# A change to a kernel

A Trainium2 kernel in raw Bass. Each change is traced through the code before it is run; then its result is given, and at the end why.

## The inputs

From the reference program:

~~~python
kernel_name = 'mk_conv_attn_hybrid_d2_conv_nchw128_r2_171883'
~~~

The reference program's inputs, by name, type and shape:

~~~text
x: float32 [4, 64, 32, 32]
L0_conv_wq: float32 [32, 64]
L0_conv_wk: float32 [32, 64]
L0_conv_wv: float32 [32, 64]
L0_conv_wo: float32 [64, 32]
L1_attn_Wq: float32 [64, 512]
L1_attn_Wk: float32 [64, 512]
L1_attn_Wv: float32 [64, 512]
L1_attn_Wo: float32 [512, 64]
L1_ffn_W: float32 [64, 64]
L1_ffn_V: float32 [64, 64]
L1_ffn_gamma: float32 [64]
L1_ffn_beta: float32 [64]
~~~

## The kernel

This version passes the check below. Parts that the changes do not touch are left out, as marked.

~~~python
import concourse.bass as bass
from concourse import mybir
from contextlib import ExitStack
B, C, N = 4, 64, 1024
MC = 32
H, D = 8, 64
P = 128
NT = N // P
CW = 512
NC = N // CW
TPC = CW // P
HEADS = B * H
PO = C + 1
CONV_ITEMS, ATTN_ITEMS = NT * NC, 9
PAIRS = H // 2
UNITS = B + B * PAIRS
ITEMS = B * CONV_ITEMS + B * H * ATTN_ITEMS
HALVES = B * NC + B * H * NC
ST_RING, MX_RING, P_RING, E_RING, Q_RING = 3, 2, 10, 10, 3
LAG = 6
# ... lines 21 to 27 stand in the diff
NEG = -1e30
ATTN_RUNS = [
    [(0, 0, 4, 0)],
    [(1, 1, 3, 0), (3, 3, 1, 3)],
# ... lines 32 to 41 left out
ATTN_MAXES = [
# ... lines 43 to 68 left out
LN1_PACE = (1, 4)
LN1_APPLY_SLOT = (27, 92, 148, 220)
KEY_SLOTS = ((35, 37), (100, 104), (154, 158), (226, 230))
MATRIX_SLOTS = (0, 2, 16, 18)
# ... lines 73 to 79 stand in the diff
    return i // CONV_ITEMS if i < CONV_ITEMS * B else B + (i - CONV_ITEMS * B) // (2 * ATTN_ITEMS)
def batch_of(v):
    return v if v < B else (v - B) // PAIRS
def runs_of(i):
    n = i - first_slot(unit_of(i))
    return [(n % NT, n // NT * TPC, TPC, 0)] if unit_of(i) < B else ATTN_RUNS[n // 2]
# ... lines 86 to 102 left out
def half_of(v, c, r):
    return v * NC + c if v < B else B * NC + (v - B) * 2 * NC + 2 * c + r
CLOSED_BY = [(v, c, 0, first_slot(v) + NT * (c + 1) - 1) for v in range(B) for c in range(NC)] \
    + [(v, c, r, first_slot(v) + 2 * ATTN_ITEM_OF_HALF[c] + r) for v in range(B, UNITS) for c in range(NC)
# ... lines 107 to 112 left out
PREPS = sorted((g, v, k) for v in range(UNITS) for k, g in enumerate(prep_slots(v)))
AUXES = sorted(
    [(-40, 0, "conv_matrix", 0)]
    + [(g, 0, "max_transpose_half", c) for c, g in enumerate(CONV_MAXT_SLOTS_0)]
    + [(first_slot(v) + (CONV_MAXT_SLOT if v < B else ATTN_MAXT_SLOT), 0, "max_transpose", v)
       for v in range(1, UNITS)]
    + [(first_slot(v) + s, 1, "project", 4 * v + k) for v in range(B)
       for k, s in enumerate({0: PROJECT_SLOTS_0, 1: PROJECT_SLOTS_1}.get(v, PROJECT_SLOTS))]
    + [(first_slot(v) + (CONV_VALUES_SLOT if v else CONV_VALUES_SLOT_0), 1, "conv_values", v) for v in range(B)]
    + [(first_slot(v) + s, 1, "queries", 2 * v + c) for v in range(B, UNITS)
       for c, s in enumerate(QUERY_SLOTS_1 if v == B else QUERY_SLOTS)]
    + [(first_slot(v) + s, 1, "values", 2 * v + c) for v in range(B, UNITS)
       for c, s in enumerate(ATTN_VALUES_SLOTS)]
    + [(g, 2, "matrix", k) for k, g in enumerate(MATRIX_SLOTS)]
# ... lines 127 to 133 stand in the diff
    while m < len(PREPS):
        n = 1 if PREPS[m][1] < B else 2
        if PREPS[m][0] == g:
            found.append(tuple(range(m, m + n)))
        m += n
    return found
def auxes_at(g):
    return [m for m, step in enumerate(AUXES) if step[0] == g]
# ... lines 142 to 147 left out
def rows(r):
    return slice(r * C, (r + 1) * C)
def build(nc, x_cm, x_tm, conv_w, conv_vo, attn_w, ffn, gb, const, out):
    f32, f16, bf16, i32 = mybir.dt.float32, mybir.dt.float16, mybir.dt.bfloat16, mybir.dt.int32
    ALU, ACT, AX = mybir.AluOpType, mybir.ActivationFunctionType, mybir.AxisListType.X
    SCALE = float(D) ** -0.5
    ctx = ExitStack()
    with ctx:
        def sb(name, shape, dt=f32):
            return ctx.enter_context(nc.sbuf_tensor(name, shape, dt))
        def sem(name):
            return ctx.enter_context(nc.semaphore(name))
        xc = sb("x_channels", [P, B * N])
        x16 = sb("x_split", [P, B * N], f16)
        tok = sb("tokens", [P, NT * B * C])
# ... lines 163 to 170 left out
        ffn_w = sb("ffn_weights", [P, 2, P])
        gbt = sb("gamma_beta", [P, 2])
        cst = sb("constants", [P, CONST_COLS])
# ... lines 174 to 195 left out
        scaled = sb("scaled_outputs", [P, NC, TPC, C])
        rden = sb("reciprocal_denominators", [P, NC, TPC])
# ... lines 198 to 200 left out
        mrow0 = [sb(f"first_minus_max_rows{i}", [TPC, P], f16) for i in range(2)]
# ... lines 202 to 208 left out
        mv = sb("ln3_mean_var", [P, NT * B, 2])
        rstd = sb("ln3_rstd", [P, NT * B])
        var_eps = sb("ln3_var_eps", [P, NT * B])
        nwt = sb("ln3_newton_scratch", [P, NT * B])
        xd = sb("ln_centred", [P, NT, C])
# ... lines 214 to 222 stand in the diff
        probs_flat = e32[:].rearrange("p r c -> p (r c)")
# ... lines 224 to 230 stand in the diff
        act_table = sb("function_of_a_constant", [P, 1])
        flag = sb("not_solved", [1, 2], i32)
        zseq = sb("seq_pre_activation", [P, 2])
        diff = x16[:].bitcast(f32)
# ... lines 235 to 246 stand in the diff
        s_tok = sem("tokens_loaded")
        s_w = sem("attn_weights_loaded")
        s_cst = sem("constants_loaded")
        s_ffn = sem("ffn_loaded")
# ... lines 251 to 259 left out
        s_aux_used = sem("aux_used")
# ... lines 261 to 268 left out
        s_scaled = sem("outputs_scaled")
        s_added = sem("outputs_added")
# ... lines 271 to 275 left out
        s_l3 = sem("ln3_ready")
        s_l3t = sem("ln3_third_batch_ready")
        s_tr = sem("ln3_transposes_in_psum")
        s_trc = sem("ln3_transposes_copied")
        s_t2 = sem("token_transposes_in_psum")
        s_t2c = sem("token_transposes_copied")
# ... lines 282 to 290 left out
        s_y = sem("sweep_chunks")
# ... lines 292 to 298 left out
        s_out = sem("out_added")
# ... lines 300 to 304 left out
        def chunk(y, k):
            return y[:, k // 2, 1 + (k % 2) * CW:1 + (k % 2 + 1) * CW]
        def of_heads(t, r):
            return t[:].rearrange("p (g r c) -> p g r c", r=2, g=H // 2)[:, :, r, :]
        def aux_by_pair():
            return AUX[:, 0:H // 2 * C].rearrange("p (g c) -> p g c", c=C)
        def link(ins):
            CHAIN[0] += 1
            ins.then_inc(s_chain, 1)
            nc.vector.wait_ge(s_chain, CHAIN[0])
        tok3 = tok[:].rearrange("p (t m) -> p t m", t=NT)
        mv4 = mv[:].rearrange("p (t b) s -> p t b s", b=B)
        def pe_split_product(o, stationary, moving):
            nc.tensor.matmul(o, stationary[0], moving[0], start=True, stop=False)
            return nc.tensor.matmul(o, stationary[1], moving[1], start=False, stop=True)
        def pe_conv_prep(m):
            _, v, k = PREPS[m]
            if m >= MX_RING:
                nc.tensor.wait_ge(s_prep_used, m - MX_RING + 1)
            o, q = MX[m % MX_RING], q_hi[v % Q_RING]
            if k == 0:
                nc.tensor.wait_ge(s_aux_used, AUX_OF["project", 4 * v + 3] + 1)
# ... lines 327 to 329 left out
        def pe_max_masks(m):
            _, v, k = PREPS[m]
            nc.tensor.wait_ge(s_prep_used, m + 2 - MX_RING)
            for r in range(2):
                opened = False
                for t, j0, tiles, at in ATTN_MAXES[k // 2][0]:
                    if j0 + tiles - 1 == t:
                        end = (at + tiles) * P
                        nc.tensor.matmul(MX[(m + r) % MX_RING][:, end - P:end], identbf[:], masks[:, 1, :],
                                         start=not opened, stop=False, skip_group_check=True)
                        opened = True
        def pe_maxes(m):
            _, v, k = PREPS[m]
            b, q = batch_of(v), q_hi[v % Q_RING]
            if k == 0:
                nc.tensor.wait_ge(s_aux_used, AUX_OF["queries", 2 * v + 1] + 1)
# ... lines 346 to 395 left out
        def pe_values(i):
# ... lines 397 to 399 left out
            if n == 0:
                nc.tensor.wait_ge(s_aux_used, values_ready(v))
# ... lines 402 to 405 left out
            for item, (j, t0, tiles, at) in value_runs(i):
                for k in range(tiles):
                    c, t = (t0 + k) // TPC, (t0 + k) % TPC
                    half = half_of(v, c, r)
                    opens = half not in OPENED
                    if opens:
                        OPENED.add(half)
                        if half >= 2:
                            nc.tensor.wait_ge(s_scaled, half - 1)
                    cols, dst = slice((at + k) * P, (at + k + 1) * P), OT[half % 2][:, t * PO:t * PO + PO]
                    if whole(item):
                        ins = nc.tensor.matmul(dst, e32[:, item % E_RING, cols], v32[v % 2][:, j, r, :],
                                               start=opens, stop=True, skip_group_check=True)
                        continue
                    hi, lo = p_hi[:, item % P_RING, cols], p_lo[:, item % P_RING, cols]
                    nc.tensor.matmul(dst, hi, v_hi[v % 2][:, j, r, :], start=opens, stop=False,
                                     skip_group_check=True)
                    nc.tensor.matmul(dst[:, 0:C], hi, v_lo[v % 2][:, j, r, :], start=False, stop=False,
                                     skip_group_check=True)
# ... lines 425 to 435 stand in the diff
            if m:
                nc.tensor.wait_ge(s_aux_used, m)
            if what == "conv_matrix":
                nc.tensor.wait_ge(s_cvo, 16)
                ins = nc.tensor.matmul(AUX[:, 0:C], cvo[:, 0:P], cvo[:, P:P + C], start=True, stop=True)
            elif what == "max_transpose_half":
                nc.tensor.wait_ge(s_rowmax, k + 1)
                ins = nc.tensor.transpose(AUX[0:TPC, 0:P], m8[0][:, k * TPC:(k + 1) * TPC],
                                          cst[:, K_IDENT:K_IDENT + P])
            elif what == "project":
# ... lines 446 to 448 left out
                cols = slice(j // 2 * P, (j // 2 + 1) * P)
                x = x16[:, v * N + j % 2 * CW:v * N + (j % 2 + 1) * CW]
                ins = pe_split_product(AUX[:], (cw_hi[:, cols], cw_lo[:, cols]), (x, x))
            elif what == "max_transpose":
                nc.tensor.wait_ge(s_rowmax, k + 2)
                tiles = NT if k < B else 2 * NT
                ins = nc.tensor.transpose(AUX[0:tiles, 0:P], m8[k % 2][:, 0:tiles], cst[:, K_IDENT:K_IDENT + P])
            elif what == "conv_values":
                for j in range(NT):
                    x = x16[:, k * N + j * P:k * N + (j + 1) * P]
                    ins = pe_split_product(AUX[:, j * C:(j + 1) * C], (x, x), (wov_hi[:], wov_lo[:]))
            elif what == "queries":
# ... lines 461 to 464 left out
                if v == B and c == 0:
                    nc.tensor.wait_ge(s_aux_used, AUX_OF["matrix", 3] + 1)
                x = xs[:, b * N + c * CW:b * N + (c + 1) * CW]
                ins = pe_split_product(AUX[:], (a_hi[:, g * P:(g + 1) * P], a_lo[:, g * P:(g + 1) * P]), (x, x))
            elif what == "values":
# ... lines 470 to 472 left out
                for t in range(TPC):
                    x = xs[:, b * N + (c * TPC + t) * P:b * N + (c * TPC + t + 1) * P]
                    ins = pe_split_product(AUX[:, t * P:(t + 1) * P], (x, x), w)
            elif what == "matrix":
# ... lines 477 to 480 left out
                for pair in range(H // 2):
                    if k < 2:
                        ins = nc.tensor.matmul(AUX[:, pair * C:(pair + 1) * C], wqT[r:r + C, pair, :],
                                               wkT[r:r + C, pair, 0:C], start=True, stop=True)
                    else:
                        ins = nc.tensor.matmul(AUX[:, pair * C:(pair + 1) * C], wvT[r:r + C, pair, :],
                                               wo[r:r + C, pair, :], start=True, stop=True)
            elif what == "keys":
                if k % 2 == 0:
                    nc.tensor.wait_ge(s_xt, k // 2 + 1)
                for t in range(TPC):
                    ins = nc.tensor.transpose(AUX[:, t * P:(t + 1) * P],
                                              xh[:, k % 2 * TPC + t, :, :].rearrange("p a c -> p (a c)"),
# ... lines 494 to 506 stand in the diff
            pe_aux(0)
            pe.wait_ge(s_cws, 1)
            for g in range(FIRST_SLOT, LAST_SLOT):
# ... lines 510 to 527 left out
                if len(items) == 2:
                    pe_score_masks(g)
                for m in pairs:
                    pe_maxes(m)
# ... lines 532 to 550 stand in the diff
                        pe.wait_ge(s_wx16, k + 1)
                    pe.wait_ge(s_y, 4 * w + k + 1)
                    yp = y16[w % 2][:, k // 2, (k % 2) * CW:(k % 2) * CW + CW]
                    nc.tensor.matmul(V_BANKS[k][:], ident16[:], wx16[:, k * CW:(k + 1) * CW], start=True, stop=False)
                    nc.tensor.matmul(V_BANKS[k][:], v16[:], yp, start=False, stop=True).then_inc(s_v, 1)
            for w in range(FULL_SWEEPS):
                for k in range(4):
                    pe.wait_ge(s_y, 4 * (HALF_SWEEPS + w) + k + 1)
                    yp = y32[w % 2][:, k // 2, (k % 2) * CW:(k % 2) * CW + CW]
                    nc.tensor.matmul(V_BANKS[k][:], ffn_w[:, 1, :], yp, start=True, stop=True).then_inc(s_v, 1)
            pe.wait_ge(s_dm, 1)
            nc.tensor.transpose(FLAG_BANK[0:1, 0:P], dmax[:, 4:5], cst[:, K_IDENT:K_IDENT + P]).then_inc(s_dmt, 1)
            pe.wait_ge(s_flag, 1)
            f = pe.value_load(flag[0:1, 0:1], min_val=0, max_val=1)
            yl = y32[FULL_SWEEPS % 2]
            with pe.If(f > 0):
                with pe.Fori(0, N) as t:
                    pe.wait_ge(s_sy, t + 1)
                    nc.tensor.matmul(SEQ_BANK[:, 0:2], ffn_w[:, 1, :],
                                     yl[:, :, bass.ds(t, 1)].rearrange("p a b -> p (a b)"),
                                     start=True, stop=True).then_inc(s_sv, 1)
        def act_item(i):
# ... lines 573 to 577 left out
            o, scale = ST[i % ST_RING], 1.0 if unit_of(i) < B else SCALE
# ... lines 579 to 584 left out
        def act_aux(m):
# ... lines 586 to 589 left out
            if what == "conv_matrix":
                nc.scalar.activation(wov_hi[:], AUX[:, 0:C], ACT.Copy).then_inc(s_aux_cast, 1)
            elif what == "project":
                v, j = k // 4, k % 4
                if j < 2:
                    nc.scalar.activation(cxs[:, v * N + j * CW:v * N + (j + 1) * CW], AUX[:], ACT.Identity,
                                         bias=cst[:, K_IDENT:K_IDENT + 1]).then_inc(s_aux_cast, 1)
                else:
                    nc.scalar.activation(q_hi[v % Q_RING][:, j % 2 * CW:(j % 2 + 1) * CW], AUX[:],
                                         ACT.Copy).then_inc(s_aux_cast, 1)
            elif what == "conv_values":
                if k >= 2:
                    nc.scalar.wait_ge(s_values, first_slot(k - 1))
                x = AUX[:].rearrange("p (t c) -> p t c", c=C)
                nc.scalar.activation(v32[k % 2][:, :, 0, 0:C], x, ACT.Copy)
                nc.scalar.activation(v_hi[k % 2][:, :, 0, 0:C], x, ACT.Copy).then_inc(s_aux_cast, 1)
            elif what == "values":
                v, c = k // 2, k % 2
                nc.scalar.wait_ge(s_values, first_slot(v - 1))
                x, tiles = AUX[:].rearrange("p (t r c) -> p t r c", r=2, c=C), slice(c * TPC, (c + 1) * TPC)
                nc.scalar.activation(v32[v % 2][:, tiles, :, 0:C], x, ACT.Copy)
                nc.scalar.activation(v_hi[v % 2][:, tiles, :, 0:C], x, ACT.Copy).then_inc(s_aux_cast, 1)
            elif what == "queries":
                nc.scalar.activation(q_hi[k // 2 % Q_RING][:, k % 2 * CW:(k % 2 + 1) * CW], AUX[:],
                                     ACT.Copy).then_inc(s_aux_cast, 1)
            elif what == "matrix":
                nc.scalar.activation(of_heads(a_hi if k < 2 else pr_hi, k % 2), aux_by_pair(),
                                     ACT.Copy).then_inc(s_aux_cast, 1)
            elif what == "keys":
# ... lines 619 to 628 stand in the diff
            act.dma_start(cst[:], const).then_inc(s_cst, 16)
            act.dma_start(aw[:].rearrange("p w g c -> p (w g c)"), attn_w).then_inc(s_w, 16)
            act.wait_ge(s_cst, 16)
            nc.scalar.activation(act_table[:], cst[:, 0:1], ACT.Exp)
            act_aux(0)
            for g in range(FIRST_SLOT, LAST_SLOT):
                for m in auxes_at(g):
                    act_aux(m)
# ... lines 637 to 651 stand in the diff
                dst = y16[(w + 1) % 2] if w < HALF_SWEEPS - 1 else y32[0]
                for k in range(4):
                    act.wait_ge(s_v, 4 * w + k + 1)
                    if w >= 1:
                        act.wait_ge(s_v, min(4 * w + k + 1, 4 * (w - 1) + k + 2))
                    nc.scalar.activation(dst[:, k // 2, 1 + (k % 2) * CW:1 + (k % 2) * CW + CW],
                                         V_BANKS[k][:], ACT.Sigmoid).then_inc(s_y, 1)
            for w in range(FULL_SWEEPS):
                dst = y32[(w + 1) % 2]
                for k in range(4):
                    act.wait_ge(s_z, 4 * w + k + 1)
                    nc.scalar.activation(dst[:, k // 2, 1 + (k % 2) * CW:1 + (k % 2) * CW + CW],
                                         zsw[:, k, :], ACT.Sigmoid).then_inc(s_y, 1)
            act.wait_ge(s_flag, 1)
            f = act.value_load(flag[0:1, 0:1], min_val=0, max_val=1)
            yl = y32[FULL_SWEEPS % 2]
            with act.If(f > 0):
                with act.Fori(0, N) as t:
                    act.wait_ge(s_sz, t + 1)
                    nc.scalar.activation(yl[:, :, bass.ds(t + 1, 1)].rearrange("p a b -> p (a b)"), zseq[:],
                                         ACT.Sigmoid).then_inc(s_sy, 1)
        def dve_prep(m):
            _, v, k = PREPS[m]
            o = MX[m % MX_RING]
# ... lines 676 to 679 left out
            else:
                _, blocks, at, step = ATTN_MAXES[k // 2]
                n = TPC // blocks
                a = amx[v % 2][:, k % 2, :]
                dst = a[:, at:at + (n - 1) * step + 1:step] if n > 1 else a[:, at:at + 1]
                nc.vector.reduce_max(dst, o[:].rearrange("p (n w) -> p n w", n=n), AX).then_inc(s_prep_used, 1)
# ... lines 686 to 698 left out
        def dve_max_rows(m):
            what, k = AUXES[m][2:]
            if what == "max_transpose_half":
                nc.vector.wait_ge(s_aux, m + 1)
                nc.vector.tensor_scalar(mrow0[k][:], AUX[0:TPC, 0:P], -1.0, None, ALU.mult).then_inc(s_aux_used, 1)
# ... lines 704 to 706 left out
            nc.vector.tensor_scalar(mrow[k % 2][0:tiles, :], AUX[0:tiles, 0:P], -1.0, None,
                                    ALU.mult).then_inc(s_aux_used, 1)
        def dve_aux(m):
# ... lines 710 to 712 left out
            if what == "conv_matrix":
                nc.vector.tensor_tensor(out=wov_lo[:], in0=AUX[:, 0:C], in1=wov_hi[:],
                                        op=ALU.subtract).then_inc(s_aux_used, 1)
            elif what == "project":
                v, j = k // 4, k % 4
                if j < 2:
                    a = cxs[64:96, v * N + j * CW:v * N + (j + 1) * CW]
                    nc.vector.tensor_tensor(out=a, in0=AUX[64:96, :], in1=a, op=ALU.subtract).then_inc(s_aux_used, 1)
                else:
                    a = q_hi[v % Q_RING][96:P, j % 2 * CW:(j % 2 + 1) * CW]
                    nc.vector.tensor_tensor(out=a, in0=AUX[96:P, :], in1=a, op=ALU.subtract).then_inc(s_aux_used, 1)
            elif what == "matrix":
                hi, lo = (of_heads(x, k % 2) for x in ((a_hi, a_lo) if k < 2 else (pr_hi, pr_lo)))
                nc.vector.tensor_tensor(out=lo, in0=aux_by_pair(), in1=hi, op=ALU.subtract).then_inc(s_aux_used, 1)
            elif what == "conv_values":
                nc.vector.tensor_tensor(out=v_lo[k % 2][:, :, 0, :], in0=AUX[:].rearrange("p (t c) -> p t c", c=C),
                                        in1=v_hi[k % 2][:, :, 0, 0:C], op=ALU.subtract).then_inc(s_aux_used, 1)
            elif what == "values":
                v, tiles = k // 2, slice(k % 2 * TPC, (k % 2 + 1) * TPC)
                nc.vector.tensor_tensor(out=v_lo[v % 2][:, tiles, :, :],
                                        in0=AUX[:].rearrange("p (t r c) -> p t r c", r=2, c=C),
                                        in1=v_hi[v % 2][:, tiles, :, 0:C], op=ALU.subtract).then_inc(s_aux_used, 1)
            elif what == "queries":
                v, cols = k // 2, slice(k % 2 * CW, (k % 2 + 1) * CW)
                nc.vector.tensor_tensor(out=q_lo[v % Q_RING][:, cols], in0=AUX[:], in1=q_hi[v % Q_RING][:, cols],
                                        op=ALU.subtract).then_inc(s_aux_used, 1)
            elif what == "keys":
                cols = slice(k * CW, (k + 1) * CW)
                nc.vector.tensor_tensor(out=xs_lo[:, cols], in0=AUX[:], in1=xs_hi[:, cols],
# ... lines 742 to 748 stand in the diff
            po = OT[i][:, 0:TPC * PO].rearrange("p (t c) -> p t c", c=PO)
            nc.vector.reciprocal(rden[:, i, :], po[:, :, C:PO].rearrange("p t c -> p (t c)")).then_inc(s_recip, 1)
            if half >= 2:
                nc.vector.wait_ge(s_added, half - 1)
            nc.vector.wait_ge(s_recip, half + 1)
            nc.vector.tensor_tensor(out=scaled[:, i, :, :], in0=po[:, :, 0:C],
                                    in1=rden[:, i, :].unsqueeze(2).to_broadcast([P, TPC, C]),
                                    op=ALU.mult).then_inc(s_scaled, 1)
        def dve_rsqrt_start(r, v):
            link(nc.vector.tensor_scalar(r.bitcast(i32), v.bitcast(i32), -0.5, 1597463007.0, ALU.mult, ALU.add))
        def dve_newton(r, v, w, ready=None):
            link(nc.vector.tensor_tensor(out=w, in0=r, in1=v, op=ALU.mult))
            link(nc.vector.scalar_tensor_tensor(out=w, in0=w, scalar=-0.5, in1=r, op0=ALU.mult, op1=ALU.mult))
            ins = nc.vector.scalar_tensor_tensor(out=r, in0=w, scalar=1.5, in1=r, op0=ALU.add, op1=ALU.mult)
            if ready is None:
                link(ins)
            else:
                ins.then_inc(ready, 1)
        def dve_ln1(group, step):
            b0, b1 = LN1_GROUPS[group]
            cols = slice(b0 * NT, b1 * NT)
            if step == 0:
                nc.vector.wait_ge(s_added, b1 * NC)
# ... lines 772 to 786 left out
        def dve_ln3_tile(b, t, first):
            if first:
                nc.vector.wait_ge(s_added, (B + (b + 1) * H) * NC)
            link(nc.vector.bn_stats(stats3[:, t, :], tok[:, (t * B + b) * C:(t * B + b + 1) * C]))
            link(nc.vector.bn_aggr(mv[:, t * B + b, :], stats3[:, t, :]))
        def ln3_views(b0, b1, t0, t1):
            return (x[:].rearrange("p (t b) -> p t b", b=B)[:, t0:t1, b0:b1] for x in (var_eps, rstd, nwt))
        def ln3_rstd(step, b0, b1, t0=0, t1=NT, ready=None):
            v, r, w = ln3_views(b0, b1, t0, t1)
            if step == 0:
                link(nc.vector.tensor_scalar_add(v, mv4[:, t0:t1, b0:b1, 1], LN_EPS))
                dve_rsqrt_start(r, v)
            else:
                dve_newton(r, v, w, ready if step == 3 else None)
        def ln3_views_of_half(k, b0, b1):
            tiles = slice(k * TPC, (k + 1) * TPC)
            shape = [P, TPC, b1 - b0, C]
            x, y = (a[:].rearrange("p (t b c) -> p t b c", b=B, c=C)[:, tiles, b0:b1, :] for a in (tok, xh3))
            mean = mv4[:, tiles, b0:b1, 0:1].to_broadcast(shape)
            scale = rstd[:].rearrange("p (t b) -> p t b", b=B)[:, tiles, b0:b1].unsqueeze(3).to_broadcast(shape)
            return x, y, mean, scale
        def dve_norms(g):
            for group in range(len(LN1_GROUPS)):
                step, off = divmod(g - LN1_SLOT[group], LN1_PACE[group])
                if off == 0 and 0 <= step < LN1_STEPS:
                    dve_ln1(group, step)
            for b in range(B - 1):
                t, odd = divmod(g - LN3_SLOT[b], 2)
                if 0 <= t < NT and not odd:
                    dve_ln3_tile(b, t, t == 0)
# ... lines 817 to 835 stand in the diff
            link(nc.vector.tensor_copy(cw_hi[:], cw[:]))
            nc.vector.tensor_tensor(out=cw_lo[:], in0=cw[:], in1=cw_hi[:], op=ALU.subtract).then_inc(s_cws, 1)
            dve.wait_ge(s_x[0], 32)
            link(nc.vector.tensor_copy(x16[:, 0:N], xc[:, 0:N]))
            nc.vector.tensor_tensor(out=x16[C:P, 0:N], in0=xc[C:P, 0:N], in1=x16[C:P, 0:N],
                                    op=ALU.subtract).then_inc(s_x16, 1)
            dve_aux(0)
            dve.wait_ge(s_cst, 16)
            nc.vector.tensor_copy(ident16[:], cst[:, K_IDENT:K_IDENT + P])
            nc.vector.tensor_copy(identbf[:], cst[:, K_IDENT:K_IDENT + P])
            nc.vector.tensor_copy(masks[:].rearrange("p a c -> p (a c)"), cst[:, K_MASK_T:K_MASK_T + 2 * P])
            for i in range(2):
# ... lines 848 to 850 left out
                ins = nc.vector.memset(y16[i][:, :, 0:1], 0.0)
            ins.then_inc(s_init, 1)
            for g in range(FIRST_SLOT, LAST_SLOT):
                for half in HALVES_AT.get(g, ()):
                    dve_scale(half)
                for m in auxes_at(g):
                    if AUXES[m][2] in ("max_transpose", "max_transpose_half"):
# ... lines 858 to 863 left out
                        dve_rowmax_half(c)
                for v in range(1, UNITS):
                    if g == prep_slots(v)[-1]:
                        dve_rowmax(v)
# ... lines 868 to 882 stand in the diff
            avg = BN_BANK
            nc.vector.tensor_copy(bwk[:, 0:1], avg[:, 0:1])
            nc.vector.tensor_tensor(out=bwk[:, 1:2], in0=bmv[:, 0:1], in1=avg[:, 0:1], op=ALU.subtract)
            nc.vector.tensor_scalar_add(bwk[:, 2:3], avg[:, 1:2], 1e-5).then_inc(s_bn3, 1)
            dve.wait_ge(s_bn3, 1)
            link(nc.vector.scalar_tensor_tensor(out=bwk[:, 3:4], in0=bwk[:, 1:2], scalar=bwk[:, 1:2], in1=bwk[:, 2:3],
                                                op0=ALU.mult, op1=ALU.add))
            r, t = bwk[:, 4:5], bwk[:, 7:8]
            nc.vector.tensor_scalar(bwk[:, 2:3], bwk[:, 3:4], -0.5, None, ALU.mult)
            dve_rsqrt_start(r, bwk[:, 3:4])
            for _ in range(3):
                link(nc.vector.scalar_tensor_tensor(out=t, in0=r, scalar=r, in1=bwk[:, 2:3],
                                                    op0=ALU.mult, op1=ALU.mult))
                link(nc.vector.scalar_tensor_tensor(out=r, in0=t, scalar=1.5, in1=r, op0=ALU.add, op1=ALU.mult))
            link(nc.vector.tensor_tensor(out=bwk[:, 5:6], in0=bwk[:, 4:5], in1=gbt[:, 0:1], op=ALU.mult))
            link(nc.vector.tensor_tensor(out=bwk[:, 7:8], in0=bwk[:, 5:6], in1=bwk[:, 0:1], op=ALU.mult))
            nc.vector.tensor_tensor(out=bwk[:, 6:7], in0=gbt[:, 1:2], in1=bwk[:, 7:8],
                                    op=ALU.subtract).then_inc(s_bn5, 1)
# ... lines 901 to 922 stand in the diff
                    if w:
                        dve.wait_ge(s_y, 4 * (HALF_SWEEPS + w) + k + 1)
# ... lines 925 to 933 stand in the diff
            nc.vector.reduce_max(dmax[:, 4:5], dmax[:, 0:4], AX).then_inc(s_dm, 1)
            dve.wait_ge(s_dmt, 1)
            link(nc.vector.reduce_max(dmax[0:1, 5:6], FLAG_BANK[0:1, 0:P], AX))
# ... lines 937 to 939 left out
            with dve.If(f > 0):
                nc.vector.memset(diff[:, 0:1], 0.0).then_inc(s_sy, 1)
                wx2 = wx[:].rearrange("p (a n) -> p a n", a=2)
                with dve.Fori(0, N) as t:
                    dve.wait_ge(s_sv, t + 1)
                    nc.vector.tensor_tensor(out=zseq[:], in0=SEQ_BANK[:, 0:2],
                                            in1=wx2[:, :, bass.ds(t, 1)].rearrange("p a b -> p (a b)"),
                                            op=ALU.add).then_inc(s_sz, 1)
# ... lines 948 to 955 stand in the diff
            nc.gpsimd.tensor_copy(x16[:, b * N:(b + 1) * N], xc[:, b * N:(b + 1) * N]).then_inc(s_xh, 1)
            nc.gpsimd.wait_ge(s_xh, b)
            nc.gpsimd.tensor_tensor(out=x16[C:P, b * N:(b + 1) * N], in0=xc[C:P, b * N:(b + 1) * N],
                                    in1=x16[C:P, b * N:(b + 1) * N], op=ALU.subtract).then_inc(s_x16, 1)
        def pool_low(i):
            nc.gpsimd.wait_ge(s_probs, i + 1)
            nc.gpsimd.tensor_tensor(out=p_lo[:, i % P_RING, :], in0=e32[:, i % E_RING, :],
                                    in1=p_hi[:, i % P_RING, :], op=ALU.subtract).then_inc(s_rest, 1)
        def pool_add(half):
            v, c, _, _ = CLOSED_BY[half]
            b = batch_of(v)
            nc.gpsimd.wait_ge(s_scaled, half + 1)
            if half:
                nc.gpsimd.wait_ge(s_added, half)
            dst = tok3[:, c * TPC:(c + 1) * TPC, b * C:(b + 1) * C]
            nc.gpsimd.tensor_tensor(out=dst, in0=scaled[:, half % 2, :, :], in1=dst, op=ALU.add).then_inc(s_added, 1)
# ... lines 972 to 976 left out
        def pool_ln1(b):
            tiles = slice(b * NT, (b + 1) * NT)
            nc.gpsimd.wait_ge(s_rstd1, 1 if b == 0 else 2)
            nc.gpsimd.wait_ge(s_added, (b + 1) * NC)
            if b:
                nc.gpsimd.wait_ge(s_aux, AUX_OF["keys", 2 * b - 1] + 1)
            pool_link(nc.gpsimd.tensor_tensor(out=xd[:], in0=tok3[:, :, b * C:(b + 1) * C],
                                              in1=mv1[:, tiles, 0:1].to_broadcast([P, NT, C]), op=ALU.subtract))
            for r in range(2):
                ins = nc.gpsimd.tensor_tensor(out=xh[:, :, r, :], in0=xd[:],
                                              in1=rstd1[:, tiles].unsqueeze(2).to_broadcast([P, NT, C]), op=ALU.mult)
            pool_link(ins)
            nc.gpsimd.memset(xh[:, :, :, 0:1], 1.0).then_inc(s_xt, 1)
        def pool_ln3(k, b0, b1, done):
            x, y, mean, scale = ln3_views_of_half(k, b0, b1)
            pool_link(nc.gpsimd.tensor_tensor(out=y, in0=x, in1=mean, op=ALU.subtract))
            nc.gpsimd.tensor_tensor(out=y, in0=y, in1=scale, op=ALU.mult).then_inc(done, 1)
        @block.gpsimd
        def _(pool):
# ... lines 996 to 998 left out
            for i, t in enumerate((wqT, wkT, wvT)):
                shape = [P, H // 2, 2, C]
                nc.gpsimd.tensor_tensor(out=t[:].rearrange("p g (k c) -> p g k c", k=2),
                                        in0=aw[:, i].unsqueeze(2).to_broadcast(shape),
                                        in1=aw[:, i, :, 0:1].unsqueeze(2).to_broadcast(shape),
                                        op=ALU.subtract).then_inc(s_wt, 1)
            pool_split_x(2)
            pool_split_x(3)
            pool.wait_ge(s_x16, B)
# ... lines 1008 to 1014 stand in the diff
                for b in range(B):
                    if g == LN1_APPLY_SLOT[b]:
                        pool_ln1(b)
                if g == LN3_PAIR_SLOT + 8:
                    pool.wait_ge(s_rstd3, 1)
                    pool.wait_ge(s_added, (B + 2 * H) * NC)
                if g == LN3_THIRD_SLOT + 8:
                    pool.wait_ge(s_rstd3, 2)
                    pool.wait_ge(s_added, (B + 3 * H) * NC)
                for k in range(NC):
                    if g == LN3_PAIR_SLOT + 8 + 4 * k:
                        pool_ln3(k, 0, 2, s_l3)
                    if g == LN3_THIRD_SLOT + 8 + 4 * k:
                        pool_ln3(k, 2, 3, s_l3t)
            ya, yb = y32[(FULL_SWEEPS - 1) % 2], y32[FULL_SWEEPS % 2]
            for k in range(4):
                pool.wait_ge(s_y, 4 * (HALF_SWEEPS + FULL_SWEEPS) + k + 1)
                nc.gpsimd.tensor_tensor(out=diff[:, k * CW:(k + 1) * CW], in0=chunk(ya, k), in1=chunk(yb, k),
                                        op=ALU.subtract).then_inc(s_df, 1)
        @block.sync
        def _(sp):
            sp.dma_start(cw[:], conv_w).then_inc(s_cw, 16)
            sp.dma_start(xc[0:C, 0:N], x_cm[0]).then_inc(s_x[0], 16)
            sp.dma_start(cvo[:], conv_vo).then_inc(s_cvo, 16)
            for b in range(1, B):
                for r in range(2):
                    sp.dma_start(xc[r * C:(r + 1) * C, b * N:(b + 1) * N], x_cm[b]).then_inc(s_x[b], 16)
            sp.dma_start(tok[:], x_tm).then_inc(s_tok, 16)
            sp.dma_start(ffn_w[:], ffn).then_inc(s_ffn, 16)
            sp.dma_start(gbt[:], gb).then_inc(s_ffn, 16)
            for m, (_, _, what, k) in enumerate(AUXES):
                if what == "max_transpose_half":
                    sp.wait_ge(s_aux_used, m + 1)
                    sp.dma_start(q_hi[0][0:1, k * CW:(k + 1) * CW], mrow0[k][:]).then_inc(s_maxrow, 16)
                elif what == "max_transpose":
                    sp.wait_ge(s_aux_used, m + 1)
# ... lines 1051 to 1053 left out
                elif what == "keys" and k % 2:
                    sp.wait_ge(s_aux_used, m + 1)
                    cols = slice(k // 2 * N, (k // 2 + 1) * N)
                    sp.dma_start(xs[0:C, cols], xs_hi[0:C, cols]).then_inc(s_xs, 16)
                    sp.dma_start(xs[C:P, cols], xs_lo[C:P, cols]).then_inc(s_xs, 16)
            def store(k):
                sp.dma_start(out[(k // 2) * P:(k // 2 + 1) * P, (k % 2) * CW:(k % 2 + 1) * CW],
                             outt[:, k * CW:(k + 1) * CW]).then_inc(s_store, 16)
            for k in range(4):
                sp.wait_ge(s_out, k + 1)
# ... lines 1064 to 1067 left out
            with sp.If(f > 0):
                for k in range(4):
                    sp.wait_ge(s_out, 4 + k + 1)
# ... lines 1071 to 1122 left out
~~~

## The check

Each version is built for the chip and then run in the instruction-level simulator with its race detector on. The run must end, and the outputs must be finite and agree with the reference within bounds. A version can fail by a data race, a semaphore race, a deadlock, NaN or inf, wrong values, a read of memory that it has not written, or a refusal by the build. The simulator fills memory that was never written with NaN and refuses most reads of bytes that still belong to an earlier tile.

## Change 1, to the kernel above

~~~diff
--- before.py
+++ after.py
@@ -21,7 +21,7 @@
 CONV_WHOLE, ATTN_WHOLE = 4, 6
 LN_EPS = 1e-5
 HALF_SWEEPS = 5
-FULL_SWEEPS = 6
+FULL_SWEEPS = 5
 RESIDUAL_LIMIT = 2.0 ** -19
 K_IDENT, K_AVG, K_MASK_T, K_MASK_R = 0, 128, 256, 384
 CONST_COLS = 512
@@ -73,7 +73,8 @@
 LN3_SLOT = (143, 215, 287)
 LN3_PAIR_SLOT = 233
 LN3_THIRD_SLOT = 305
-LN3_TRANSPOSE_SLOTS, WX_SLOTS, TOKEN_SLOTS = (248, 256), (252, 262), (266, 270)
+LN3_TRANSPOSE_SLOTS, WX_SLOTS = (248, 256, 350), (252, 262, 352)
+LAST_STATS_SLOT = 346
 def first_slot(v):
     return CONV_ITEMS * v if v < B else CONV_ITEMS * B + 2 * ATTN_ITEMS * (v - B)
 def unit_of(i):
@@ -127,7 +128,6 @@
     + [(g, 3, "keys", 2 * b + c) for b in range(B) for c, g in enumerate(KEY_SLOTS[b])]
     + [(g, 4, "ln3_transpose", k) for k, g in enumerate(LN3_TRANSPOSE_SLOTS)]
     + [(g, 4, "wx", k) for k, g in enumerate(WX_SLOTS)]
-    + [(g, 4, "token_transpose", k) for k, g in enumerate(TOKEN_SLOTS)]
 )
 def preps_at(g):
     found, m = [], 0
@@ -214,9 +214,9 @@
         xh = sb("ln_out", [P, NT, 2, C])
         xh3 = sb("ln3_tokens", [P, NT * B * C])
         xh3T = sb("ln3_channels", [P, 2 * N])
-        t2T = sb("tokens_channels", [P, 2 * N])
+        t2T = sb("tokens_channels", [P, CW])
         wx = xc[:, 2 * N:4 * N]
-        wx_raw = xc[:, 0:N]
+        wx_raw = xc[:, 0:2 * N]
         wx16 = sb("wx_fp16", [P, 2 * N], f16)
         v16 = sb("v_fp16", [P, P], f16)
         y16 = [sb(f"y_fp16_{i}", [P, 2, N + 1], f16) for i in range(2)]
@@ -224,7 +224,7 @@
         y32 = [probs_flat[:, i * 2 * (N + 1):(i + 1) * 2 * (N + 1)].rearrange("p (a n) -> p a n", a=2)
                for i in range(2)]
         zsw = x16[:].bitcast(f32).rearrange("p (k c) -> p k c", k=4)
-        bst = sb("bn_stats", [P, 4, 6])
+        bst = sb("bn_stats", [P, 8, 6])
         bmv = sb("bn_mean_var", [P, 2])
         bwk = sb("bn_scratch", [P, 8])
         dmax = sb("last_step_max", [P, 6])
@@ -235,12 +235,11 @@
         outt = xh3T
         banks = [ctx.enter_context(nc.psum_tensor(f"bank{i}", [P, CW], f32)) for i in range(8)]
         ST, MX, OT, AUX = banks[0:3], banks[3:5], banks[5:7], banks[7]
-        LN_BANKS = {2: MX[0], 3: MX[1]}
-        WX_BANKS = {2: ST[1], 3: ST[2]}
-        T2_BANKS = {2: ST[0], 3: AUX}
-        BN_BANK = OT[0]
+        LN_BANK, WX_BANK, BN_BANK = MX[0], ST[2], OT[0]
         V_BANKS = [MX[0], MX[1], OT[1], OT[0]]
-        FLAG_BANK, SEQ_BANK = ST[0], ST[1]
+        T2_BANKS = [ST[0], ST[1], AUX, MX[1]]
+        FLAG_BANK, SEQ_BANK = MX[0], MX[1]
+        HW = CW // 2
         s_x = [sem(f"x_loaded_{b}") for b in range(B)]
         s_cw = sem("conv_weights_loaded")
         s_cvo = sem("conv_value_weights_loaded")
@@ -425,11 +424,12 @@
                     ins = nc.tensor.matmul(dst, lo, v_hi[v % 2][:, j, r, :], start=False, stop=True,
                                            skip_group_check=True)
             ins.then_inc(s_values, 1)
+        def pe_transpose(dst, source, k, t):
+            g = ((k % 2) * TPC + t) * B * C + (k // 2) * P
+            return nc.tensor.transpose(dst[:, t * P:(t + 1) * P], source[:, g:g + P], cst[:, K_IDENT:K_IDENT + P])
         def pe_transposes(dst, source, k):
             for t in range(TPC):
-                g = ((k % 2) * TPC + t) * B * C + (k // 2) * P
-                ins = nc.tensor.transpose(dst[:, t * P:(t + 1) * P], source[:, g:g + P],
-                                          cst[:, K_IDENT:K_IDENT + P])
+                ins = pe_transpose(dst, source, k, t)
             return ins
         def pe_aux(m):
             _, _, what, k = AUXES[m]
@@ -494,13 +494,13 @@
                                               cst[:, K_IDENT:K_IDENT + P])
             elif what == "ln3_transpose":
                 nc.tensor.wait_ge(s_l3, k + 1)
+                if k == 2:
+                    nc.tensor.wait_ge(s_l3t, 1)
                 ins = pe_transposes(AUX, xh3, k)
             elif what == "wx":
                 if k == 0:
                     nc.tensor.wait_ge(s_ffn, 32)
                 ins = nc.tensor.matmul(AUX[:], ffn_w[:, 0, :], xh3T[:, k * CW:(k + 1) * CW], start=True, stop=True)
-            else:
-                ins = pe_transposes(AUX, tok, k)
             ins.then_inc(s_aux, 1)
         @block.tensor
         def _(pe):
@@ -532,19 +532,25 @@
                 if len(items) == 2:
                     pe_scores(g)
             pe.wait_ge(s_l3t, 2)
-            for k in (2, 3):
-                pe.wait_ge(s_l3, k + 1)
-                pe_transposes(LN_BANKS[k], xh3, k).then_inc(s_tr, 1)
-                if k == 2:
-                    pe_transposes(T2_BANKS[2], tok, 2).then_inc(s_t2, 1)
-                pe.wait_ge(s_trc, k - 1)
-                nc.tensor.matmul(WX_BANKS[k][:], ffn_w[:, 0, :], xh3T[:, k * CW:(k + 1) * CW],
+            for t in range(TPC):
+                pe.wait_ge(s_l3, 4 + t)
+                ins = pe_transpose(LN_BANK, xh3, 3, t)
+                if t % 2:
+                    ins.then_inc(s_tr, 1)
+            for h in range(2):
+                pe.wait_ge(s_trc, h + 1)
+                cols = slice(h * HW, (h + 1) * HW)
+                nc.tensor.matmul(WX_BANK[:, cols], ffn_w[:, 0, :], xh3T[:, 3 * CW + h * HW:3 * CW + (h + 1) * HW],
                                  start=True, stop=True).then_inc(s_wxp, 1)
+            pe_transposes(T2_BANKS[3], tok, 3).then_inc(s_t2, 1)
             pe.wait_ge(s_bn1, 1)
             nc.tensor.matmul(BN_BANK[:, 0:2], cst[:, K_AVG:K_AVG + P], bmv[:], start=True, stop=True) \
                 .then_inc(s_bn2, 1)
-            pe_transposes(T2_BANKS[3], tok, 3).then_inc(s_t2, 1)
+            pe.wait_ge(s_aux_used, len(AUXES))
+            for k in range(3):
+                pe_transposes(T2_BANKS[k], tok, k).then_inc(s_t2, 1)
             pe.wait_ge(s_bn3, 1)
+            pe.wait_ge(s_t2c, 1)
             for w in range(HALF_SWEEPS):
                 for k in range(4):
                     if w == 0:
@@ -619,10 +625,8 @@
                 nc.scalar.activation(xs_hi[:, k * CW:(k + 1) * CW], AUX[:], ACT.Copy).then_inc(s_aux_cast, 1)
             elif what == "ln3_transpose":
                 nc.scalar.activation(xh3T[:, k * CW:(k + 1) * CW], AUX[:], ACT.Copy).then_inc(s_aux_used, 1)
-            elif what == "wx":
+            else:
                 nc.scalar.activation(wx_raw[:, k * CW:(k + 1) * CW], AUX[:], ACT.Copy).then_inc(s_aux_used, 1)
-            else:
-                nc.scalar.activation(t2T[:, k * CW:(k + 1) * CW], AUX[:], ACT.Copy).then_inc(s_aux_used, 1)
         @block.scalar
         def _(act):
             act.dma_start(xc[C:P, 0:N], x_cm[0]).then_inc(s_x[0], 16)
@@ -637,15 +641,15 @@
                 for i in items_at(g):
                     act_item(i)
             nc.scalar.activation(act_table[:], cst[:, 0:1], ACT.Sigmoid)
-            for k in (2, 3):
-                act.wait_ge(s_tr, k - 1)
-                nc.scalar.activation(xh3T[:, k * CW:(k + 1) * CW], LN_BANKS[k][:], ACT.Copy).then_inc(s_trc, 1)
-            for k in (2, 3):
-                act.wait_ge(s_t2, k - 1)
-                nc.scalar.activation(t2T[:, k * CW:(k + 1) * CW], T2_BANKS[k][:], ACT.Copy).then_inc(s_t2c, 1)
+            for h in range(2):
+                act.wait_ge(s_tr, h + 1)
+                nc.scalar.activation(xh3T[:, 3 * CW + h * HW:3 * CW + (h + 1) * HW], LN_BANK[:, h * HW:(h + 1) * HW],
+                                     ACT.Copy).then_inc(s_trc, 1)
+            act.wait_ge(s_t2, 1)
+            nc.scalar.activation(t2T[:], T2_BANKS[3][:], ACT.Copy).then_inc(s_t2c, 1)
             act.wait_ge(s_bn5, 1)
             for k in range(4):
-                src = wx_raw[:, k * CW:(k + 1) * CW] if k < 2 else WX_BANKS[k][:]
+                src = wx_raw[:, k * CW:(k + 1) * CW] if k < 3 else WX_BANK[:]
                 nc.scalar.activation(y16[0][:, k // 2, 1 + (k % 2) * CW:1 + (k % 2) * CW + CW],
                                      src, ACT.Sigmoid, scale=bwk[:, 5:6], bias=bwk[:, 6:7]).then_inc(s_y, 1)
             for w in range(HALF_SWEEPS):
@@ -742,7 +746,8 @@
                                         op=ALU.subtract).then_inc(s_aux_used, 1)
             elif what == "wx":
                 nc.vector.wait_ge(s_aux_used, m + 1)
-                nc.vector.bn_stats(bst[:, k, :], wx_raw[:, k * CW:(k + 1) * CW])
+                for h in range(2):
+                    nc.vector.bn_stats(bst[:, 2 * k + h, :], wx_raw[:, (2 * k + h) * HW:(2 * k + h + 1) * HW])
         def dve_scale(half):
             nc.vector.wait_ge(s_values, CLOSED_BY[half][3] + 1)
             i = half % 2
@@ -817,19 +822,22 @@
             for slot, b0, b1 in ((LN3_PAIR_SLOT, 0, 2), (LN3_THIRD_SLOT, 2, 3)):
                 if g - slot in (0, 2, 4, 6):
                     ln3_rstd((g - slot) // 2, b0, b1, ready=s_rstd3)
-        def last_batch(c):
-            nc.vector.wait_ge(s_added, half_of(UNITS - 1, c, 1) + 1)
+            if g == LAST_STATS_SLOT:
+                nc.vector.wait_ge(s_added, half_of(UNITS - 1, 0, 1) + 1)
+                last_stats(0)
+            if 0 < g - LAST_STATS_SLOT <= 4:
+                ln3_rstd(g - LAST_STATS_SLOT - 1, B - 1, B, 0, TPC)
+            if g == LAST_STATS_SLOT + 5:
+                x, y, mean, scale = ln3_views_of_half(0, B - 1, B)
+                link(nc.vector.tensor_tensor(out=y, in0=x, in1=mean, op=ALU.subtract))
+                nc.vector.tensor_tensor(out=y, in0=y, in1=scale, op=ALU.mult).then_inc(s_l3, 1)
+        def last_stats(c):
             for t in range(c * TPC, (c + 1) * TPC):
                 ins = nc.vector.bn_stats(stats3[:, t, :], tok[:, (t * B + B - 1) * C:(t + 1) * B * C])
             link(ins)
             for t in range(c * TPC, (c + 1) * TPC):
                 ins = nc.vector.bn_aggr(mv[:, t * B + B - 1, :], stats3[:, t, :])
             link(ins)
-            for step in range(4):
-                ln3_rstd(step, B - 1, B, c * TPC, (c + 1) * TPC)
-            x, y, mean, scale = ln3_views_of_half(c, B - 1, B)
-            link(nc.vector.tensor_tensor(out=y, in0=x, in1=mean, op=ALU.subtract))
-            nc.vector.tensor_tensor(out=y, in0=y, in1=scale, op=ALU.mult).then_inc(s_l3, 1)
         @block.vector
         def _(dve):
             dve.wait_ge(s_cw, 16)
@@ -868,15 +876,24 @@
                 for m in auxes_at(g):
                     dve_aux(m)
                 dve_norms(g)
-            nc.vector.tensor_copy(v16[:], ffn_w[:, 1, :])
-            last_batch(0)
-            last_batch(1)
+            dve.wait_ge(s_added, HALVES - 1)
+            dve.wait_ge(s_scaled, HALVES)
+            dst = tok3[:, TPC:NT, (B - 1) * C:B * C]
+            link(nc.vector.tensor_tensor(out=dst, in0=scaled[:, (HALVES - 1) % 2, :, :], in1=dst, op=ALU.add))
+            last_stats(1)
+            for step in range(4):
+                ln3_rstd(step, B - 1, B, TPC, NT)
+            for t in range(TPC, NT):
+                n = t * B + B - 1
+                nc.vector.tensor_scalar(xh3[:, n * C:(n + 1) * C], tok[:, n * C:(n + 1) * C], mv[:, n, 0:1],
+                                        rstd[:, n:n + 1], ALU.subtract, ALU.mult).then_inc(s_l3, 1)
             for i in range(2):
                 nc.vector.memset(y32[i][:, :, 0:1], 0.0)
+            nc.vector.tensor_copy(v16[:], ffn_w[:, 1, :])
             dve.wait_ge(s_wxp, 1)
-            nc.vector.bn_stats(bst[:, 2, :], WX_BANKS[2][:])
+            nc.vector.bn_stats(bst[:, 6, :], WX_BANK[:, 0:HW])
             dve.wait_ge(s_wxp, 2)
-            link(nc.vector.bn_stats(bst[:, 3, :], WX_BANKS[3][:]))
+            link(nc.vector.bn_stats(bst[:, 7, :], WX_BANK[:, HW:CW]))
             nc.vector.bn_aggr(bmv[:], bst[:].rearrange("p k c -> p (k c)")).then_inc(s_bn1, 1)
             dve.wait_ge(s_bn1, 1)
             dve.wait_ge(s_bn2, 1)
@@ -901,22 +918,21 @@
             dve.wait_ge(s_bn5, 1)
             for dst, done in ((wx16, s_wx16), (wx, s_wx)):
                 for k in range(4):
-                    dve.wait_ge(s_y, k + 1)
-                    src = wx_raw[:, k * CW:(k + 1) * CW] if k < 2 else WX_BANKS[k][:]
+                    src = wx_raw[:, k * CW:(k + 1) * CW] if k < 3 else WX_BANK[:]
                     nc.vector.tensor_scalar(dst[:, k * CW:(k + 1) * CW], src, bwk[:, 5:6], bwk[:, 6:7],
                                             ALU.mult, ALU.add).then_inc(done, 1)
             ya, yb = y32[(FULL_SWEEPS - 1) % 2], y32[FULL_SWEEPS % 2]
             ALL = 4 * (HALF_SWEEPS + FULL_SWEEPS)
             def out_add(k):
-                dve.wait_ge(s_y, ALL + k + 1)
-                nc.vector.tensor_tensor(out=outt[:, k * CW:(k + 1) * CW], in0=t2T[:, k * CW:(k + 1) * CW],
+                nc.vector.tensor_tensor(out=outt[:, k * CW:(k + 1) * CW], in0=T2_BANKS[k][:] if k < 3 else t2T[:],
                                         in1=chunk(yb, k), op=ALU.add).then_inc(s_out, 1)
             def step_max(k):
                 dve.wait_ge(s_df, k + 1)
                 return nc.vector.tensor_reduce(out=dmax[:, k:k + 1], in_=diff[:, k * CW:(k + 1) * CW], axis=AX,
                                                op=ALU.max, apply_absolute_value=True)
             dve.wait_ge(s_wx, 4)
-            dve.wait_ge(s_t2c, 2)
+            dve.wait_ge(s_t2, 4)
+            dve.wait_ge(s_t2c, 1)
             for w in range(FULL_SWEEPS):
                 for k in range(4):
                     dve.wait_ge(s_v, 4 * (HALF_SWEEPS + w) + k + 1)
@@ -925,9 +941,11 @@
                     nc.vector.tensor_tensor(out=zsw[:, k, :], in0=V_BANKS[k][:], in1=wx[:, k * CW:(k + 1) * CW],
                                             op=ALU.add).then_inc(s_z, 1)
                     if w == FULL_SWEEPS - 1 and k == 2:
+                        dve.wait_ge(s_y, ALL + 1)
                         out_add(0)
             step_max(0)
             for k in range(1, 4):
+                dve.wait_ge(s_y, ALL + k + 1)
                 out_add(k)
                 ins = step_max(k)
             link(ins)
@@ -948,8 +966,7 @@
                 dve.wait_ge(s_sy, N + 1)
                 dve.wait_ge(s_store, 4 * 16)
                 for k in range(4):
-                    nc.vector.tensor_tensor(out=outt[:, k * CW:(k + 1) * CW], in0=t2T[:, k * CW:(k + 1) * CW],
-                                            in1=chunk(yb, k), op=ALU.add).then_inc(s_out, 1)
+                    out_add(k)
         def pool_split_x(b):
             nc.gpsimd.wait_ge(s_x[b], 32)
             nc.gpsimd.wait_ge(s_x16, b)
@@ -1008,7 +1025,8 @@
             pool.wait_ge(s_tok, 16)
             for g in range(0, LAST_SLOT):
                 for half in HALVES_AT.get(g, ()):
-                    pool_add(half)
+                    if half < HALVES - 1:
+                        pool_add(half)
                 for i in items_at(g):
                     if not whole(i):
                         pool_low(i)
~~~

### Trace

1. The diff in order.
 - `FULL_SWEEPS` goes from 6 to 5: y32 parity, s_y totals.
 - Slots: a third ln3_transpose (350) and wx (352), `LAST_STATS_SLOT` 346, token_transpose gone from AUXES.
 - Buffers: t2T shrinks to CW columns, wx_raw grows to xc[:, 0:2N], bst grows to 8 rows.
 - Banks: LN_BANK=MX[0], WX_BANK=ST[2], T2_BANKS=[ST0, ST1, AUX, MX1], FLAG=MX[0], SEQ=MX[1].
 - PE: `pe_transpose`, the s_l3t wait for k==2, and a new tail (s_l3, s_tr, s_trc, s_wxp, s_t2, s_t2c).
 - ACT: half-bank copies, one t2T copy, SBUF source for k<3.
 - DVE: two bn_stats per wx chunk, stats at slots 346 to 351, the last add, per-tile normalisation, the s_y wait dropped before wx16/wx, `out_add` from PSUM.
 - Pool: half 71 is skipped.

2. Sweep parity. Half sweep w=4 writes y32[0]. Full sweep w=0 reads y32[0] and writes y32[1]; w=2 does the same; w=4 writes y32[1]. `yb = y32[FULL_SWEEPS % 2]` is y32[1], and ya is y32[0]. s_y ends at 4+20+20=44. ALL=40, so `ALL + k + 1` runs 41 to 44, and Pool's wait is the same number. If five sweeps leave a residual, the flag starts the sequential branch on the same yl. This closes.

3. Slot 346. UNITS=20, HALVES=72, first_slot(19)=334. half_of(19,0,1)=8+60+1=69, so DVE waits s_added>=70. Does DVE block before it has scaled half 69? Half c=0 holds ten causal tile pairs, four per item; the two printed runs cover eight, so the third item should close it: 334+4+1=339. With LAG 6 its values come near slot 345. HALVES_AT is left out. In the loop `dve_scale` precedes `dve_norms`, so any scale slot up to 346 suffices. Pool's add of half 69 depends only on that scale and s_added. No printed line shows a cycle.

4. Slot 350. PE waits `s_l3 >= 3`, and DVE raises it at slot 351. Can DVE reach 351 while PE stands at 350? Halves 70 and 71 close at items 350 and 351, whose values come after PE slot 350, so their scales lie beyond. In the printed body of `dve_aux`, ln3_transpose has no branch. Its prelude (lines 710 to 712) is left out; ACT increments s_aux_used, not s_aux_cast, for this step, so a cast wait can hardly apply. DVE then runs 347 to 350 (`ln3_rstd` steps 0 to 3 on tiles 0..3) and 351 (the normalisation, inc to 3). The stall clears.

5. s_l3 numbers. Pool's pair gives 1 and 2, DVE at 351 gives 3, and four tail tiles give 4 to 7. PE waits 3, then `4 + t` for t=0..3. Batch 2 is covered by s_l3t 1 for tiles 0..3 and 2 for tiles 4..7. Pool's two increments were consumed at slots 248 and 256, and ACT/DVE progress follows those, so DVE's increments cannot stand in for them.

6. AUX order. The m of wx k=2 follows that of ln3_transpose k=2, and `wait_ge(s_aux_used, m)` orders ACT's write of xh3T[:, 1024:1536] before the matmul. wx_raw chunk 2 occupies batch 1 of xc, whose split into x16 ended long before. DVE reads it after `s_aux_used >= m+1`. bst rows 0 to 5 come from there and 6 and 7 from WX_BANK: eight chunks of 256, equally weighted. The final `link` on row 7 precedes bn_aggr; VectorE is a strict FIFO in the Trainium skill's PSUM page.

7. The last half. Pool skips half 71, so s_added ends at 71; DVE waits 71 and s_scaled 72. The add uses scaled[:, 1] and tok tiles 4..7 of batch 3, after Pool's half 70. A `link` follows, then last_stats(1). The removed wait for 72 was in `last_batch`. `dve_scale(71)` needs only 70. Other printed waits reach 56 at most.

8. Per-tile tensor_scalar. The two pointer scalars, mv[:, n, 0:1] and rstd[:, n:n+1], are both fp32 [P,1] and linked earlier. n=t*4+3 writes the batch 3 columns; `pe_transpose` with k=3 reads (4+t)*256+128 onward, 128 columns. These match. v16 is now cast later, but before s_bn3, which PE waits for.

9. Bank reuse. MX[0] had its preps consumed before DVE raised s_l3 to 4. ST banks: DVE waited s_scaled 72, hence values of item 351, hence its ACT reads. AUX: PE waits `len(AUXES)`. T2_BANKS[3]=MX[1] is also V_BANKS[1], and PE waits s_t2c 1 before the sweeps. T2_BANKS 0..2 are never overwritten, since FLAG and SEQ moved to MX[0] and MX[1], so the repeated `out_add` in the If still finds them. s_t2: chunk 3 gives 1, the others 4; ACT waits 1, DVE waits 4 and s_t2c 1.

10. Half-bank pipelining. After t=1, s_tr=1 and ACT reads LN_BANK[:, 0:256]; PE meanwhile may transpose t=2 into columns 256..383 of the same bank, waiting only on s_l3 6. Likewise DVE's bn_stats of WX_BANK[:, 0:256] may overlap the h=1 matmul into 256..511. Bytes are disjoint, so no value is at stake by address. The Trainium skill's PSUM page, however, says two engines in one bank and quadrant collide even on disjoint columns.

11. The dropped `dve.wait_ge(s_y, k + 1)`. ACT's sigmoid for k=3 and DVE's tensor_scalar for k=3 both read WX_BANK after s_bn5 and may overlap. It is read against read, with no ordering of data lost: wx16 and wx do not overlap wx_raw. By that page this too is a collision on the chip. Whether the simulator's detector works by bank or by bytes no printed line shows.

12. The start flag of WX h=1 clears bits only, and nothing accumulates there. The y32 memset follows s_scaled 72, hence the last reads of e32 by PE. outt=xh3T is rewritten after the wx matmuls. For k < 3 `out_add` has one PSUM input and one SBUF input, which is legal. SBUF use falls.

13. Weighing. Data, counts and lifetimes close throughout. Two things stay open: the same-bank accesses of steps 10 and 11, which would be B if the detector works by bank, and the unseen slot of half 69. The riskiest access is ACT's read of LN_BANK[:, 0:HW], closed for its own bytes by `act.wait_ge(s_tr, h + 1)`. The forecast is a pass, held with moderate confidence, with a bank conflict as the main alternative.

Verdict before the run: it passes the check (chance of passing: 60 in 100).

### Result

The version failed with a data race.

~~~text
PsumBankConflict: PSUM bank conflict (core 0): Activation READ(bank3) and the earlier PE WRITE(bank3) both use PSUM bank 3, partitions 0-31, and nothing orders them: the earlier instruction is PE instruction #6393 and engine Activation is only synchronized with PE instructions through #6391.
Prior Instruction I-7511 :  PE Matmult wait:S[ln3_ready]>=7 out=[dt.float32@bank3_set+384:[[512, 128], [1, 128]]] in=[dt.float32@constants_set:[[512, 128], [1, 128]], dt.float32@ln3_tokens_set+1920:[[2048, 128], [1, 128]]] start_tensor_calc=True stop_tensor_calc=True is_transpose=True tile_size=(128, 128) tile_position=(0, 0)  update:S[ln3_transposes_in_psum]++1
Current Instruction I-9572 : ACT Activation wait:S[ln3_transposes_in_psum]>=1 out=[dt.float32@ln3_channels_set+1536:[[2048, 128], [1, 256]]] in=[dt.float32@bank3_set:[[512, 128], [1, 256]], 0, 1, 0] func=ActivationFunctionType.Copy  update:S[ln3_transposes_copied]++1
~~~

## Trying a fix

Step 10 found this: bank3 is LN_BANK, PE #6393 is the t=3 transpose at column 384, and ACT, waiting s_tr 1, is synchronized only through #6391, t=1. Step 10's WX_BANK overlap and step 11's shared read are the same slip and are mended too.

~~~diff
--- before.py
+++ after.py
@@ -236,5 +236,5 @@
         banks = [ctx.enter_context(nc.psum_tensor(f"bank{i}", [P, CW], f32)) for i in range(8)]
         ST, MX, OT, AUX = banks[0:3], banks[3:5], banks[5:7], banks[7]
-        LN_BANK, WX_BANK, BN_BANK = MX[0], ST[2], OT[0]
+        LN_BANKS, WX_BANK, BN_BANK = MX, ST[2], OT[0]
         V_BANKS = [MX[0], MX[1], OT[1], OT[0]]
         T2_BANKS = [ST[0], ST[1], AUX, MX[1]]
@@ -535,5 +535,5 @@
             for t in range(TPC):
                 pe.wait_ge(s_l3, 4 + t)
-                ins = pe_transpose(LN_BANK, xh3, 3, t)
+                ins = pe_transpose(LN_BANKS[t // 2], xh3, 3, t)
                 if t % 2:
                     ins.then_inc(s_tr, 1)
@@ -644,5 +644,5 @@
             for h in range(2):
                 act.wait_ge(s_tr, h + 1)
-                nc.scalar.activation(xh3T[:, 3 * CW + h * HW:3 * CW + (h + 1) * HW], LN_BANK[:, h * HW:(h + 1) * HW],
+                nc.scalar.activation(xh3T[:, 3 * CW + h * HW:3 * CW + (h + 1) * HW], LN_BANKS[h][:, h * HW:(h + 1) * HW],
                                      ACT.Copy).then_inc(s_trc, 1)
             act.wait_ge(s_t2, 1)
@@ -891,7 +891,6 @@
                 nc.vector.memset(y32[i][:, :, 0:1], 0.0)
             nc.vector.tensor_copy(v16[:], ffn_w[:, 1, :])
-            dve.wait_ge(s_wxp, 1)
+            dve.wait_ge(s_wxp, 2)
             nc.vector.bn_stats(bst[:, 6, :], WX_BANK[:, 0:HW])
-            dve.wait_ge(s_wxp, 2)
             link(nc.vector.bn_stats(bst[:, 7, :], WX_BANK[:, HW:CW]))
             nc.vector.bn_aggr(bmv[:], bst[:].rearrange("p k c -> p (k c)")).then_inc(s_bn1, 1)
@@ -920,4 +919,6 @@
                 for k in range(4):
                     src = wx_raw[:, k * CW:(k + 1) * CW] if k < 3 else WX_BANK[:]
+                    if k == 3:
+                        dve.wait_ge(s_y, 4)
                     nc.vector.tensor_scalar(dst[:, k * CW:(k + 1) * CW], src, bwk[:, 5:6], bwk[:, 6:7],
                                             ALU.mult, ALU.add).then_inc(done, 1)
~~~

The two transpose halves now use MX[0] and MX[1]. PE waits s_trc 2 before T2_BANKS[3] reuses MX[1]. DVE reads WX_BANK after both matmuls, and for k=3 only after ACT's fourth s_y, which needs only s_bn5, so no cycle arises. No buffer grows. Later aliases, the shared s_l3 count or values may still hide a fault, but the printed orders close, so a pass is likely. Chance of passing: 84 in 100.

The patched version passed the check.

In the patched version the check found no bank conflict; it was not run on a chip. The patch cures the fault and keeps the half-bank transposes. It gives up the overlap of DVE's first `bn_stats` with the h=1 matmul, and that of the k=3 reads. No run tested the two `WX_BANK` repairs alone, so the need for either is not proven by a run.

## Why change 1 failed

The deciding rule is that two engines may not access one PSUM bank and quadrant unordered, even at disjoint columns. The Trainium skill's PSUM page and the message both state it.

The kernel before the change was safe because `pe_transposes(LN_BANKS[k], xh3, k).then_inc(s_tr, 1)` signalled after the whole bank.

A chip would be harmed if the accesses overlap: that page gives `PSUM_COLLISION`, with wrong data for colliding readers.

The trace in hindsight. Step 10 reached the fault through the write of t=2: "PE meanwhile may transpose t=2 into columns 256..383 of the same bank". It also cited the rule that decides it, then step 11 left the matter open on whether the detector works by bank. That rule goes by bank and quadrant, so it was enough to count the pair as a fault before the run, without knowing the detector's unit. Step 13 closed the riskiest access with `act.wait_ge(s_tr, h + 1)` "for its own bytes". That is the wrong unit, since for h=0 the wait covers t=1 and not t=2 or t=3. Step 7 is also wrong that the other printed waits on s_added "reach 56 at most": `pool_add(70)` waits for 70, and so does DVE at slot 346. Both stay below the final 71, so this slip did not cause the failure.

Step 10's second pair, `bn_stats` on `WX_BANK[:, 0:HW]` against the h=1 matmul, breaks the same rule. The patched version orders it with `dve.wait_ge(s_wxp, 2)` before the first `bn_stats`.

Step 11's ACT and DVE reads of `WX_BANK` were also unordered, and the PSUM page counts read against read as a collision. The patched version adds `dve.wait_ge(s_y, 4)` before DVE's k=3 `tensor_scalar`. The failing run reported neither of these two pairs.

To carry over. When a PSUM hand-off between two engines is cut into parts of one bank, check that every access the other engine makes to that bank and quadrant is ordered before or after the read, not only the writes to the columns read. Either engine's wait may set the order, and two reads by different engines count as well.
